# A change to a kernel

A Trainium2 kernel in raw Bass. Each change is traced through the code before it is run; then its result is given, and at the end why.

## The inputs

From the reference program:

~~~python
kernel_name = 'mk_adj_preln_d1_adj_r2_1b1718'
_drawn_inputs = setup_inputs
def setup_inputs(seed: int=0):
    np.random.seed(seed)
    _w = jnp.asarray
    def _rec_inputs():
        import jax
        import jax.numpy as jnp
        _gk = jax.random.key(seed)
        x = -0.0001538 + 1 * jax.random.normal(jax.random.fold_in(_gk, 1), (128, 128, 384), jnp.float32)
        _a = jax.random.bernoulli(jax.random.fold_in(_gk, 2), 0.125, (128, 128, 128))
        _a = jnp.logical_or(_a, jnp.swapaxes(_a, -1, -2))
        _a = jnp.logical_or(_a, jnp.eye(128, dtype=bool))
        adj = _a
        return (x, adj)
    x, adj = _rec_inputs()
    def _L0_gnn_setup():
        import jax, jax.numpy as jnp
        import numpy as np
        B, S, H = (4, 1024, 384)
        NUM_HEADS = 6
        HEAD_SIZE = H // NUM_HEADS
        NEG = -9000000000000000.0
        def _heads(x):
            b, s, _ = x.shape
            return x.reshape(b, s, NUM_HEADS, HEAD_SIZE).transpose(0, 2, 1, 3)
        key = jax.random.key(seed)
        ks = jax.random.split(key, 10)
        seq_inputs = jax.random.normal(ks[0], (B, S, H), dtype=jnp.float32)
        gm = jax.random.randint(ks[1], (B, S, S), 0, 2) > 0
        graph_mask = gm | jnp.eye(S, dtype=bool)[None]
        sc = 1.0 / np.sqrt(H)
        Wq = jax.random.normal(ks[2], (H, H), dtype=jnp.float32) * sc
        bq = jnp.zeros((H,), dtype=jnp.float32)
        Wk = jax.random.normal(ks[3], (H, H), dtype=jnp.float32) * sc
        bk = jnp.zeros((H,), dtype=jnp.float32)
        Wv = jax.random.normal(ks[4], (H, H), dtype=jnp.float32) * sc
        bv = jnp.zeros((H,), dtype=jnp.float32)
        Wf = jax.random.normal(ks[5], (H, H), dtype=jnp.float32) * sc
        bf = jnp.zeros((H,), dtype=jnp.float32)
        return {'seq_inputs': seq_inputs, 'Wq': Wq, 'bq': bq, 'Wk': Wk, 'bk': bk, 'Wv': Wv, 'bv': bv, 'Wf': Wf, 'bf': bf, 'graph_mask': graph_mask}
    _L0_gnn_all = _L0_gnn_setup()
    _L0_gnn_in = {k: v for k, v in _L0_gnn_all.items() if k in ('Wq', 'bq', 'Wk', 'bk', 'Wv', 'bv', 'Wf', 'bf')}
    del _L0_gnn_all
    return {'x': x, 'adj': adj, 'L0_gnn_Wq': _L0_gnn_in['Wq'], 'L0_gnn_bq': _L0_gnn_in['bq'], 'L0_gnn_Wk': _L0_gnn_in['Wk'], 'L0_gnn_bk': _L0_gnn_in['bk'], 'L0_gnn_Wv': _L0_gnn_in['Wv'], 'L0_gnn_bv': _L0_gnn_in['bv'], 'L0_gnn_Wf': _L0_gnn_in['Wf'], 'L0_gnn_bf': _L0_gnn_in['bf']}
def setup_inputs(seed=0):
    import zlib
    import numpy as np
    out = dict(_drawn_inputs(seed))
    spreads = {'L0_gnn_bq': (0.0, 0.8),
     'L0_gnn_bk': (0.0, 0.8),
     'L0_gnn_bv': (0.0, 0.1),
     'L0_gnn_bf': (0.0, 0.1)}
    factors = {}
    for name, (base, spread) in spreads.items():
        noise = np.random.default_rng([zlib.crc32(name.encode()), seed]).standard_normal(out[name].shape)
        drawn = base * np.exp(spread * noise) if base else spread * noise
        out[name] = jnp.asarray(drawn.astype(out[name].dtype))
    for name, factor in factors.items():
        out[name] = (out[name] * factor).astype(out[name].dtype)
    return out
~~~

## The kernel

This version passes the check below. Parts that the changes do not touch are left out, as marked.

~~~python
from contextlib import ExitStack
import concourse.bass as bass
from concourse import mybir
F32 = mybir.dt.float32
F16 = mybir.dt.float16
I32 = mybir.dt.int32
U8 = mybir.dt.uint8
ALU = mybir.AluOpType
ACT = mybir.ActivationFunctionType
AX = mybir.AxisListType
GRAPHS, NODES, FEAT = 128, 128, 384
HEADS, HEAD = 6, 64
PAIRS = HEADS // 2
KT = FEAT // 128
GROUP = 4
COLS = GROUP * NODES
DUOS = GRAPHS // 2
RING = 4
NEG = -9000000000000000.0
EPS = 1e-5
SCALE = 1.0 / HEAD ** 0.5
LOAD, STATS, NORM, TURN, AHEAD, VALUES = 7, 6, 5, 4, 2, 1
CONTEXT, LATE = 2, 3
EXPONENT = 0x7F800000
TOP = 16.0
# ... lines 26 to 31 stand in the diff
        def sb(name, shape, dt=F32):
            return ctx.enter_context(nc.sbuf_tensor(name, shape, dt))
        def ps(name, shape):
# ... lines 35 to 38 left out
        w_hi = {n: sb(f"w_hi_{n}", [128, KT, FEAT], F16) for n in "qkvf"}
        w_lo = {n: sb(f"w_lo_{n}", [128, KT, FEAT], F16) for n in "qkvf"}
# ... lines 41 to 44 left out
        out_bias = sb("out_bias", [128, FEAT])
# ... lines 46 to 54 left out
        unscale = sb("unscale", [128, 2])
# ... lines 56 to 61 left out
        x_res = sb("x_res", [128, RING, 2, FEAT])
        adj_in = sb("adj_in", [128, 2, GROUP, NODES], U8)
        mask = sb("mask", [128, 2, NODES])
# ... lines 65 to 70 left out
        ht = sb("ht", [128, 2, 2, 2 * KT, 2 * NODES], F16)
        q_hi = sb("q_hi", [128, 2, PAIRS, COLS], F16)
        q_lo = sb("q_lo", [128, 2, PAIRS, COLS], F16)
        k_hi = sb("k_hi", [128, 2, PAIRS, COLS], F16)
        k_lo = sb("k_lo", [128, 2, PAIRS, COLS], F16)
        v_hi = sb("v_hi", [128, RING, 2, FEAT], F16)
        v_lo = sb("v_lo", [128, RING, 2, FEAT], F16)
        s = sb("s", [128, 2, 2, HEADS, NODES])
        neg_max = sb("neg_max", [128, 2, 2, HEADS])
        sums = sb("sums", [128, 2, 2, HEADS])
        inv_sums = sb("inv_sums", [128, 2, 2, HEADS])
        parts = sb("parts", [128, 2, 2, 2, HEADS * NODES], F16)
        pt = sb("pt", [128, 2, 2, 2 * HEADS, NODES], F16)
        ct_hi = sb("ct_hi", [128, 2, 2, PAIRS, NODES], F16)
        ct_lo = sb("ct_lo", [128, 2, 2, PAIRS, NODES], F16)
        y = sb("y", [128, 2, FEAT])
        ps_s = ps("ps_s", [128, 2, 2, 512])
        ps_qk = [ps(f"ps_qk{i}", [128, COLS]) for i in range(2)]
        ps_m = ps("ps_m", [128, 2, 512])
# ... lines 90 to 107 left out
        xr_loaded = [sem(f"xr_loaded{r}") for r in range(RING)]
        adj_loaded = [sem(f"adj_loaded{p}") for p in range(2)]
# ... lines 110 to 119 left out
        qk_out = sem("qk_out")
        v_ps = sem("v_ps")
        v_hi_ready = sem("v_hi_ready")
        v_ready = sem("v_ready")
        mask_ready = sem("mask_ready")
        scores_ps = sem("scores_ps")
        masked = sem("masked")
        max_ready = sem("max_ready")
        exp_done = sem("exp_done")
        inv_ready = sem("inv_ready")
        probs_ready = sem("probs_ready")
        parts_hi = sem("parts_hi")
        parts_lo = sem("parts_lo")
        turned = [[sem(f"turned{b}{i}") for i in range(2)] for b in range(2)]
        ct_ps = sem("ct_ps")
        ct_hi_ready = sem("ct_hi_ready")
        ct_lo_ready = sem("ct_lo_ready")
        proj_ps = sem("proj_ps")
        xb_ready = sem("xb_ready")
        y_ready = sem("y_ready")
        stored = [sem(f"stored{i}") for i in range(2)]
        def valid(u):
            return not isinstance(u, int) or 0 <= u < DUOS
# ... lines 143 to 157 stand in the diff
        adj_rows = adj.rearrange("g q k -> q g k")
        block = ctx.enter_context(nc.Block())
        @block.sync
        def _(sp):
            def load_weight(n, w):
                sp.dma_start(w_raw[n][:, :, :], w.rearrange("(k p) n -> p k n", p=128)).then_inc(w_loaded[n], 16)
            def weights(t):
# ... lines 165 to 177 left out
            def slot(t, k):
                static = isinstance(t, int)
                if valid(t + LOAD):
                    u, r = t + LOAD, (k + LOAD) % RING
                    if static and t < FIRST:
                        wait(sp, h_ready, u - RING + 1)
                    else:
                        wait(sp, h_lo_ready, t + TURN + 1)
                    sp.dma_start(x_in[:, r, :, :], x_rows[:, bass.ds(2 * u, 2), :]).then_inc(x_loaded[r], 16)
                def store_first():
# ... lines 188 to 195 stand in the diff
                        if static:
                            wait(sp, h_lo_ready, u + 1)
                            wait(sp, v_ps, 2 * t + 2)
                            wait(sp, qk_ps, 3 * t + 6 if t >= 0 else 0)
                        sp.dma_start_transpose(ht[:, ((k + TURN) % RING) // 2, (k + TURN) % 2, :, :].rearrange("p a (g n) -> p (a g) n", g=2),
                                               h_parts[:, b, :, :].rearrange("p a n -> p (a n)")).then_inc(h_turned[b], 16)
                def load_residual():
                    if valid(t):
                        if not static or t >= FIRST:
                            wait(sp, parts_lo, 2 * t - 1)
                        sp.dma_start(x_res[:, k, :, :], x_rows[:, bass.ds(2 * t, 2), :]).then_inc(xr_loaded[k], 16)
                def turn_first():
                    if valid(t - 1):
                        if static:
                            wait(sp, parts_lo, 2 * t - 1)
                        sp.dma_start_transpose(pt[:, (k - 1) % 2, 0, :, :], parts[:, (k - 1) % 2, 0, :, :].rearrange("p a n -> p (a n)")
                                               ).then_inc(turned[(k - 1) % 2][0], 16)
                def store_second():
# ... lines 214 to 246 stand in the diff
        def _(pe):
            mm = nc.tensor.matmul
            def split_product(psum, parts_a, parts_b, inc):
                todo = [(a, b, i) for i in range(KT) for a, b in ((0, 0), (0, 1), (1, 0))]
                for n, (a, b, i) in enumerate(todo):
                    last = mm(psum, parts_a[a](i), parts_b[b](i), start=n == 0, stop=n == len(todo) - 1)
                last.then_inc(*inc)
            def output_bias():
                pe.wait_ge(bv_ready, 1)
                pe.wait_ge(w_loaded["f"], 16)
                for i in range(KT):
                    last = mm(ps_s[:, 0, 0, 0:FEAT], bv_wide[:, i, :], w_raw["f"][:, i, :], start=i == 0, stop=i == KT - 1)
                last.then_inc(ob_ps, 1)
            def weights(t):
                if t == -4:
                    pe.wait_ge(largest_ready, 1)
                    nc.tensor.transpose(ps_s[0:4, 0, 1, 0:128], largest[:, :], ident[:, :]).then_inc(largest_ps, 1)
                if t == -3:
                    pe.wait_ge(diagonal_ready, 1)
# ... lines 266 to 271 stand in the diff
                    if not valid(t + AHEAD):
                        return
                    tile = 3 * (k % 2) + i
                    wn, pair = "qk"[TILE[tile][0]], TILE[tile][1]
                    group, at = 1 - k // 2, slice(pair * 128, (pair + 1) * 128)
# ... lines 277 to 285 left out
                def values(i):
# ... lines 287 to 289 left out
                    ku = (k + VALUES) % RING
                    if i == 0:
                        wait(pe, ct_lo_ready, t - 2)
                        if static and u == 0:
# ... lines 294 to 319 stand in the diff
                    at = (k % 2) * 2 + i
                    cols = slice(at * NODES, (at + 1) * NODES)
                    wait(pe, masked, 2 * (t - 1) + 1 + i)
                    if i == 0 and k % 2 == 0:
                        wait(pe, qk_out, 3 * t + 6)
# ... lines 325 to 380 stand in the diff
                values(0)
# ... lines 382 to 393 stand in the diff
            def upper_weights():
                act.wait_ge(scale_ready, 1)
                for n in "qkvf":
                    i = "qkvf".index(n)
                    activation(w_hi[n][:, :, :], w_raw[n][:, :, :], ACT.Copy, scale=w_scale[:, i:i + 1]
                               ).then_inc(w_hi_ready, 1)
            def weights(t):
                if t == -3:
                    upper_weights()
            def slot(t, k):
# ... lines 404 to 415 left out
                def v_upper(i):
                    u = t + VALUES
                    if not valid(u):
                        return
                    wait(act, v_ps, 2 * u + 1 + i)
                    wait(act, ct_ps, u - RING + 1)
                    activation(v_hi[:, (k + VALUES) % RING, i, :], ps_m[:, i, 0:FEAT], ACT.Copy).then_inc(v_hi_ready, 1)
                def exponentials(i, odd, u=t - 1, b=(k - 1) % 2):
                    if not valid(u):
                        return
                    if odd == 0:
                        wait(act, max_ready, 2 * u + 1 + i)
                    for hd in range(odd * PAIRS, (odd + 1) * PAIRS):
                        last = activation(s[:, b, i, hd, :], s[:, b, i, hd, :], ACT.Exp,
                                          bias=neg_max[:, b, i, hd:hd + 1], accum_out=sums[:, b, i, hd:hd + 1])
                    if odd == 1:
                        last.then_inc(exp_done, 1)
                def upper_context():
                    u = t - LATE
# ... lines 435 to 448 stand in the diff
                               ACT.Copy).then_inc(ct_hi_ready, 1)
                def upper_probs(i):
                    u = t - 1
                    if not valid(u):
                        return
                    wait(act, probs_ready, 2 * u + 1 + i)
                    b = (k - 1) % 2
                    wait(act, turned[b][i], 8 * (u - b))
                    activation(parts[:, (k - 1) % 2, i, 0, :], s[:, (k - 1) % 2, i, :, :].rearrange("p h n -> p (h n)"),
                               ACT.Copy).then_inc(parts_hi, 1)
                def norm(i):
# ... lines 460 to 465 left out
                    last = activation(h[:, b, :, i, :], x_in[:, r, i, :].rearrange("p (a n) -> p a n", a=KT), ACT.Relu,
                                      bias=shift[:, b, i, 1:2], scale=rstd[:, b, i, 1:2])
                    if i == 1:
                        last.then_inc(h_ready, 1)
                def upper_h():
                    u, b = t + NORM, (k + NORM) % 2
                    if not valid(u):
                        return
                    wait(act, h_ready, u + 1)
# ... lines 475 to 496 stand in the diff
                exponentials(0, 1)
                exponentials(1, 0)
                qk_upper(1)
                exponentials(1, 1)
                v_upper(0)
                upper_probs(0)
                norm(0)
                qk_upper(2)
                upper_probs(1)
# ... lines 506 to 512 stand in the diff
            scalar = nc.vector.tensor_scalar
            def low_weights(names):
                for n in names:
                    i = "qkvf".index(n)
                    dve.wait_ge(w_hi_ready, i + 1)
                    nc.vector.scalar_tensor_tensor(out=w_lo[n][:, :, :], in0=w_raw[n][:, :, :],
                                                   scalar=w_scale[:, i:i + 1], in1=w_hi[n][:, :, :],
                                                   op0=ALU.mult, op1=ALU.subtract).then_inc(w_lo_ready, 1)
# ... lines 521 to 574 left out
            def slot(t, k):
                static = isinstance(t, int)
                def residual(i, u=t - LATE):
                    if not valid(u):
                        return
# ... lines 580 to 591 stand in the diff
                                                   in1=x_res[:, ku, i, :], op0=ALU.mult, op1=ALU.add
                                                   ).then_inc(y_ready, 1)
                def qk_lower(i):
                    if not valid(t + AHEAD):
                        return
                    which, pair = TILE[3 * (k % 2) + i]
# ... lines 598 to 603 left out
                def reciprocals(i, u=t - 1, b=(k - 1) % 2):
                    if not valid(u):
                        return
                    wait(dve, exp_done, 2 * u + 1 + i)
                    nc.vector.reciprocal(inv_sums[:, b, i, :], sums[:, b, i, :]).then_inc(inv_ready, 1)
# ... lines 609 to 618 left out
                def maxima(i, u, b):
                    if not valid(u):
                        return
                    wait(dve, masked, 2 * u + 1 + i)
                    nc.vector.tensor_reduce(neg_max[:, b, i, :], s[:, b, i, :, :], AX.X, ALU.max,
                                            negate=True).then_inc(max_ready, 1)
# ... lines 625 to 633 left out
                def spread_done():
                    if valid(t + STATS):
                        wait(dve, bn_done, 2 * (t + STATS) + 2)
                def mean_and_variance():
                    if not valid(t + STATS):
                        return
# ... lines 640 to 651 stand in the diff
                        return
                    b = (k - LATE) % 2
                    wait(dve, ct_hi_ready, u + 1)
                    tt(ct_lo[:, b, :, :, :].rearrange("p g a n -> p g (a n)"), ps_m[:, :, 0:FEAT],
                       ct_hi[:, b, :, :, :].rearrange("p g a n -> p g (a n)"), ALU.subtract).then_inc(ct_lo_ready, 1)
                def lower_probs(i):
                    u = t - 1
                    if not valid(u):
                        return
                    wait(dve, parts_hi, 2 * u + 1 + i)
                    tt(parts[:, (k - 1) % 2, i, 1, :], s[:, (k - 1) % 2, i, :, :].rearrange("p h n -> p (h n)"),
                       parts[:, (k - 1) % 2, i, 0, :],
                       ALU.subtract).then_inc(parts_lo, 1)
                def lower_v(i):
                    u = t + VALUES
                    if not valid(u):
                        return
                    wait(dve, v_hi_ready, 2 * u + 1 + i)
# ... lines 670 to 724 stand in the diff
                qk_lower(0)
                reciprocals(0)
                spread()
                spread_done()
                residual(0)
# ... lines 730 to 732 left out
                lower_v(0)
                lower_probs(0)
                qk_lower(2)
                lower_probs(1)
                lower_v(1)
# ... lines 738 to 744 stand in the diff
            nc.gpsimd.memset(ones[:, :], 1.0).then_inc(pool_const, 1)
            nc.gpsimd.memset(minus_half[:, :], -0.5).then_inc(pool_const, 1)
# ... lines 747 to 752 left out
            def weights(t):
# ... lines 754 to 757 left out
            def slot(t, k):
# ... lines 759 to 778 left out
                def wait_for_mask():
                    if valid(t):
                        if k % 2 == 0:
                            wait(pool, adj_loaded[k // 2], 4 * (t - k) + 16)
                        wait(pool, masked, 2 * t)
                def mask_of():
                    if not valid(t):
                        return
                    nc.gpsimd.tensor_scalar(mask[:, :, :], adj_in[:, k // 2, 2 * (k % 2):2 * (k % 2) + 2, :], -NEG, NEG,
                                            ALU.mult, ALU.add).then_inc(mask_ready, 1)
# ... lines 789 to 804 left out
                def normalised(i):
                    u, b = t - 1, (k - 1) % 2
                    if not valid(u):
                        return
                    wait(pool, inv_ready, 2 * u + 1 + i)
                    nc.gpsimd.tensor_tensor(s[:, b, i, :, :], s[:, b, i, :, :],
                                            inv_sums[:, b, i, :].unsqueeze(2).to_broadcast([128, HEADS, NODES]),
# ... lines 812 to 824 stand in the diff
                wait_for_mask()
                normalised(0)
# ... lines 827 to 833 stand in the diff
    import concourse.bacc as _bacc
    from concourse import mybir as _mybir
# ... lines 836 to 847 left out
~~~

## The check

Each version is built for the chip and then run in the instruction-level simulator with its race detector on. The run must end, and the outputs must be finite and agree with the reference within bounds. A version can fail by a data race, a semaphore race, a deadlock, NaN or inf, wrong values, a read of memory that it has not written, or a refusal by the build. The simulator fills memory that was never written with NaN and refuses most reads of bytes that still belong to an earlier tile. The race detector takes semaphore waits and drains, with what follows from them, as order. Queue order serves between TensorE's matmuls and transposes, except in the row-tile case below; on another engine it does not order a compute instruction's write after an earlier compute instruction's read, whatever the distance. It also counts as data races, when nothing orders them, two engines on one PSUM bank and 32-partition quadrant, reads included; two matmuls from different row tiles of one tiling mode into one bank and quadrant; and two Pool instructions in which different Q7 cores both read or both write the same 16 partitions, the cores being counted from each operand's start partition. A wait on an engine's compute instruction covers its earlier compute instructions. Most reads of SBUF or PSUM bytes last written under another tensor's name are refused, padding included.

## Change 1, to the kernel above

~~~diff
--- before.py
+++ after.py
@@ -26,6 +26,7 @@
 TINY = 2.0 ** -100
 FIRST, LOOP_END = 4, 56
 ENDING = DUOS - 2
+IN_PLACE = DUOS - RING
 def graph_attention(nc, x, adj, Wq, bq, Wk, bk, Wv, bv, Wf, bf, out):
     ctx = ExitStack()
     with ctx:
@@ -143,15 +144,16 @@
         def wait(eng, semaphore, value):
             if not isinstance(value, int) or value > 0:
                 eng.wait_ge(semaphore, value)
-        def slots(eng, slot, weights=lambda t: None):
+        def slots(eng, slot, ending, weights=lambda t: None):
             for t in range(-LOAD, FIRST):
                 weights(t)
                 slot(t, t % RING)
             with eng.Fori(FIRST, LOOP_END - RING + 1, RING) as base:
                 for i in range(RING):
                     slot(base + i, i)
-            for t in range(LOOP_END, DUOS + LATE):
+            for t in range(LOOP_END, ENDING):
                 slot(t, t % RING)
+            ending()
         TILE = [(0, 0), (1, 0), (1, 1), (0, 1), (1, 2), (0, 2)]
         x_rows = x.rearrange("g n f -> n g f")
         out_rows = out.rearrange("g n f -> n g f")
@@ -188,8 +190,7 @@
                     if valid(t - LATE):
                         wait(sp, y_ready, 2 * (t - LATE) + 1)
                         sp.dma_start(out_rows[:, bass.ds(2 * (t - LATE), 1), :].rearrange("n g f -> n (g f)"),
-                                     x_res[:, (k - LATE) % RING, 0, :] if static and t - LATE >= ENDING else y[:, 0, :]
-                                     ).then_inc(stored[0], 16)
+                                     y[:, 0, :]).then_inc(stored[0], 16)
                 def turn_h():
                     if valid(t + TURN):
                         u, b = t + TURN, (k + TURN) % 2
@@ -214,33 +215,52 @@
                     if valid(t - LATE):
                         wait(sp, y_ready, 2 * (t - LATE) + 2)
                         sp.dma_start(out_rows[:, bass.ds(2 * (t - LATE) + 1, 1), :].rearrange("n g f -> n (g f)"),
-                                     x_res[:, (k - LATE) % RING, 1, :] if static and t - LATE >= ENDING else y[:, 1, :]
-                                     ).then_inc(stored[1], 16)
+                                     y[:, 1, :]).then_inc(stored[1], 16)
                 def turn_second():
                     if valid(t - 1):
                         if static:
                             wait(sp, parts_lo, 2 * t)
                         sp.dma_start_transpose(pt[:, (k - 1) % 2, 1, :, :], parts[:, (k - 1) % 2, 1, :, :].rearrange("p a n -> p (a n)")
                                                ).then_inc(turned[(k - 1) % 2][1], 16)
-                if static and t > ENDING:
-                    load_residual()
-                    turn_first()
-                    turn_second()
-                    store_first()
-                    store_second()
-                else:
-                    store_first()
-                    turn_h()
-                    load_residual()
-                    turn_first()
-                    store_second()
-                    turn_second()
+                store_first()
+                turn_h()
+                load_residual()
+                turn_first()
+                store_second()
+                turn_second()
                 if k % 2 == 0 and valid(t + 2) and (not static or t >= -2):
                     at = 1 - k // 2
                     wait(sp, mask_ready, t)
                     sp.dma_start(adj_in[:, at, :, :], adj_rows[:, bass.ds(2 * t + GROUP, GROUP), :]
                                  ).then_inc(adj_loaded[at], 16)
-            slots(sp, slot, weights)
+            def ending():
+                def load_residual(u):
+                    wait(sp, y_ready, 2 * (u - RING) + 2)
+                    sp.dma_start(x_res[:, u % RING, :, :], x_rows[:, 2 * u:2 * u + 2, :]).then_inc(xr_loaded[u % RING], 16)
+                def turn(i, u):
+                    wait(sp, parts_lo, 2 * u + 1 + i)
+                    sp.dma_start_transpose(pt[:, u % 2, i, :, :], parts[:, u % 2, i, :, :].rearrange("p a n -> p (a n)")
+                                           ).then_inc(turned[u % 2][i], 16)
+                def store(i, u):
+                    wait(sp, y_ready, 2 * u + 1 + i)
+                    sp.dma_start(out_rows[:, 2 * u + i, :], x_res[:, u % RING, i, :] if u >= IN_PLACE else y[:, i, :]
+                                 ).then_inc(stored[i], 16)
+                load_residual(62)
+                store(0, 59)
+                turn(0, 61)
+                store(1, 59)
+                load_residual(63)
+                turn(1, 61)
+                turn(0, 62)
+                turn(1, 62)
+                store(0, 60)
+                store(1, 60)
+                turn(0, 63)
+                turn(1, 63)
+                for u in range(61, DUOS):
+                    for i in range(2):
+                        store(i, u)
+            slots(sp, slot, ending, weights)
             for i in range(2):
                 sp.wait_ge(stored[i], 16 * DUOS)
         @block.tensor
@@ -266,6 +286,31 @@
                     mm(ps_s[:, 0, 1, 128:132], ones[0:4, :], diagonal[:, :], start=True, stop=True).then_inc(power_ps, 1)
                     output_bias()
             pe.wait_ge(pool_const, 6)
+            def value_product(to, i, ku, inc):
+                at = slice(i * NODES, (i + 1) * NODES)
+                split_product(to, [lambda n: ht[:, ku // 2, ku % 2, n, at], lambda n: ht[:, ku // 2, ku % 2, KT + n, at]],
+                              [lambda n: w_hi["v"][:, n, :], lambda n: w_lo["v"][:, n, :]], inc)
+            def projection_product(to, i, b, inc):
+                split_product(to, [lambda n: ct_hi[:, b, i, n, :], lambda n: ct_lo[:, b, i, n, :]],
+                              [lambda n: w_hi["f"][:, n, :], lambda n: w_lo["f"][:, n, :]], inc)
+            def score_products(i, group, cols):
+                for pair in range(PAIRS):
+                    for n, (a, b) in enumerate(((q_hi, k_hi), (q_hi, k_lo), (q_lo, k_hi))):
+                        for odd in range(2):
+                            rows = slice(odd * HEAD, (odd + 1) * HEAD)
+                            last = mm(ps_s[:, i, odd, pair * NODES:(pair + 1) * NODES], a[rows, group, pair, cols],
+                                      b[rows, group, pair, cols], start=n == 0, stop=n == 2)
+                last.then_inc(scores_ps, 1)
+            def context_products(to, i, ku):
+                for pair in range(PAIRS):
+                    at = slice(pair * NODES, (pair + 1) * NODES)
+                    for n, (a, b) in enumerate(((v_hi, 0), (v_lo, 0), (v_hi, HEADS))):
+                        for odd in range(2):
+                            rows = slice(odd * HEAD, (odd + 1) * HEAD)
+                            f = (2 * pair + odd) * HEAD
+                            last = mm(to[rows, at], a[:, ku, i, f:f + HEAD],
+                                      pt[:, ku % 2, i, b + odd * PAIRS + pair, :], start=n == 0, stop=n == 2)
+                return last
             def slot(t, k):
                 static = isinstance(t, int)
                 def qk_tile(i):
@@ -294,26 +339,19 @@
                             wait(pe, w_lo_ready, 3)
                     else:
                         wait(pe, y_ready, 2 * (t - LATE) + 1)
-                    at = slice(i * NODES, (i + 1) * NODES)
-                    split_product(ps_m[:, i, 0:FEAT],
-                                  [lambda n: ht[:, ku // 2, ku % 2, n, at], lambda n: ht[:, ku // 2, ku % 2, KT + n, at]],
-                                  [lambda n: w_hi["v"][:, n, :], lambda n: w_lo["v"][:, n, :]], (v_ps, 1))
+                    value_product(ps_m[:, i, 0:FEAT], i, ku, (v_ps, 1))
                 def projection(i):
                     u = t - LATE
                     if not valid(u):
                         return
                     to, b = ps_m[:, 1 - i, 0:FEAT], (k - LATE) % 2
-                    if static and u >= ENDING:
-                        to = ps_s[:, i, 0, 0:FEAT] if u == ENDING else ps_qk[i][:, 0:FEAT]
-                        wait(pe, ct_lo_ready, 2 * u - ENDING + 1 + i)
-                    elif i == 0:
+                    if i == 0:
                         wait(pe, ct_lo_ready, u + 1)
                         if static and u == 0:
                             wait(pe, w_lo_ready, 4)
                     elif valid(t + VALUES):
                         wait(pe, v_ready, 2 * (t + VALUES) + 1)
-                    split_product(to, [lambda n: ct_hi[:, b, i, n, :], lambda n: ct_lo[:, b, i, n, :]],
-                                  [lambda n: w_hi["f"][:, n, :], lambda n: w_lo["f"][:, n, :]], (proj_ps, 1))
+                    projection_product(to, i, b, (proj_ps, 1))
                 def scores(i):
                     if not valid(t):
                         return
@@ -325,56 +363,18 @@
                     if static and t == 0 and i == 0:
                         wait(pe, ob_ready, 1)
                         wait(pe, unscale_ready, 3)
-                    for pair in range(PAIRS):
-                        for n, (a, b) in enumerate(((q_hi, k_hi), (q_hi, k_lo), (q_lo, k_hi))):
-                            for odd in range(2):
-                                rows = slice(odd * HEAD, (odd + 1) * HEAD)
-                                last = mm(ps_s[:, i, odd, pair * NODES:(pair + 1) * NODES], a[rows, k // 2, pair, cols],
-                                          b[rows, k // 2, pair, cols], start=n == 0, stop=n == 2)
-                    last.then_inc(scores_ps, 1)
+                    score_products(i, k // 2, cols)
                 def context(i, u, ku):
                     if not valid(u):
                         return
-                    final = static and u >= ENDING
-                    to = ps_m[:, i, :]
-                    if final:
-                        to = ps_qk[i] if u == ENDING else ps_s[:, i, 1, :]
                     wait(pe, turned[ku % 2][i], 8 * (u - ku % 2) + 16)
-                    if final:
-                        wait(pe, v_ready, 2 * u + 2)
-                    elif i == 1:
-                        if valid(t + VALUES):
-                            wait(pe, v_ready, 2 * (t + VALUES) + 2)
-                        else:
-                            wait(pe, v_ready, 2 * u + 2)
-                            wait(pe, y_ready, 2 * (t - LATE) + 1)
+                    if i == 1:
+                        wait(pe, v_ready, 2 * (t + VALUES) + 2)
                     else:
                         wait(pe, y_ready, 2 * (t - LATE) + 2)
-                    for pair in range(PAIRS):
-                        at = slice(pair * NODES, (pair + 1) * NODES)
-                        for n, (a, b) in enumerate(((v_hi, 0), (v_lo, 0), (v_hi, HEADS))):
-                            for odd in range(2):
-                                rows = slice(odd * HEAD, (odd + 1) * HEAD)
-                                f = (2 * pair + odd) * HEAD
-                                last = mm(to[rows, at], a[:, ku, i, f:f + HEAD],
-                                          pt[:, ku % 2, i, b + odd * PAIRS + pair, :], start=n == 0, stop=n == 2)
-                    if i == 0 or final:
+                    last = context_products(ps_m[:, i, :], i, ku)
+                    if i == 0:
                         last.then_inc(ct_ps, 1)
-                if static and t >= ENDING:
-                    scores(0)
-                    scores(1)
-                if static and t == DUOS:
-                    context(0, ENDING, ENDING % RING)
-                    context(1, ENDING, ENDING % RING)
-                    projection(0)
-                    projection(1)
-                    return
-                if static and t > DUOS:
-                    context(0, t - 2, (k - 2) % RING)
-                    projection(0)
-                    context(1, t - 2, (k - 2) % RING)
-                    projection(1)
-                    return
                 qk_tile(0)
                 qk_tile(1)
                 projection(0)
@@ -382,12 +382,60 @@
                 qk_tile(2)
                 values(1)
                 projection(1)
-                if not static or t < ENDING:
-                    scores(0)
-                    scores(1)
+                scores(0)
+                scores(1)
                 context(1, t - CONTEXT, (k - CONTEXT) % RING)
                 context(0, t - CONTEXT, (k - CONTEXT) % RING)
-            slots(pe, slot, weights)
+            def ending():
+                def scores(i, u):
+                    wait(pe, masked, 2 * (u - 1) + 1 + i)
+                    if i == 0 and u == ENDING:
+                        wait(pe, qk_out, 6 * DUOS // 2)
+                    at = (u % 2) * 2 + i
+                    score_products(i, u % RING // 2, slice(at * NODES, (at + 1) * NODES))
+                def context(u):
+                    for i in (1, 0):
+                        wait(pe, turned[u % 2][i], 8 * (u - u % 2) + 16)
+                        last = context_products(ps_qk[i] if u == 62 else ps_m[:, i, :], i, u % RING)
+                        if i == 0:
+                            last.then_inc(ct_ps, 1)
+                scores(0, 62)
+                scores(1, 62)
+                wait(pe, ct_lo_ready, 60)
+                projection_product(ps_m[:, 1, 0:FEAT], 0, 59 % 2, (proj_ps, 1))
+                value_product(ps_m[:, 0, 0:FEAT], 0, 63 % RING, (v_ps, 1))
+                scores(0, 63)
+                projection_product(ps_qk[0][:, 0:FEAT], 1, 59 % 2, (proj_ps, 1))
+                value_product(ps_qk[1][:, 0:FEAT], 1, 63 % RING, (v_ps, 1))
+                scores(1, 63)
+                wait(pe, y_ready, 2 * 59 + 1)
+                wait(pe, v_ready, 2 * 63 + 1)
+                context(60)
+                wait(pe, ct_lo_ready, 61)
+                wait(pe, y_ready, 2 * 59 + 2)
+                projection_product(ps_qk[0][:, 0:FEAT], 0, 60 % 2, (proj_ps, 1))
+                wait(pe, v_ready, 2 * 63 + 2)
+                projection_product(ps_qk[1][:, 0:FEAT], 1, 60 % 2, (proj_ps, 1))
+                context(61)
+                wait(pe, y_ready, 2 * 60 + 2)
+                context(62)
+                wait(pe, ct_lo_ready, 62)
+                wait(pe, masked, 2 * 63 + 1)
+                for i in range(2):
+                    projection_product(ps_s[:, 0, i, 0:FEAT], i, 61 % 2, (proj_ps, 1))
+                wait(pe, ct_lo_ready, 63)
+                wait(pe, masked, 2 * 63 + 2)
+                projection_product(ps_s[:, 1, 0, 0:FEAT], 0, 62 % 2, (proj_ps, 1))
+                for i in range(2):
+                    wait(pe, turned[1][i], 8 * 62 + 16)
+                    context_products(ps_m[:, i, :], i, 63 % RING).then_inc(ct_ps, 1)
+                    if i == 0:
+                        projection_product(ps_s[:, 1, 1, 0:FEAT], 1, 62 % 2, (proj_ps, 1))
+                for i in range(2):
+                    wait(pe, ct_lo_ready, 64 + i)
+                    wait(pe, y_ready, 2 * 61 + 1 + i)
+                    projection_product(ps_s[:, 0, i, 0:FEAT], i, 63 % 2, (proj_ps, 1))
+            slots(pe, slot, ending, weights)
         @block.scalar
         def _(act):
             activation = nc.scalar.activation
@@ -435,14 +483,6 @@
                     if not valid(u):
                         return
                     b = (k - LATE) % 2
-                    if static and u >= ENDING:
-                        for i in range(2):
-                            wait(act, ct_ps, 2 * u - ENDING + 1 + i)
-                            wait(act, proj_ps, 2 * u - 2)
-                            activation(ct_hi[:, b, i, :, :].rearrange("p a n -> p (a n)"),
-                                       ps_qk[i][:, 0:FEAT] if u == ENDING else ps_s[:, i, 1, 0:FEAT],
-                                       ACT.Copy).then_inc(ct_hi_ready, 1)
-                        return
                     wait(act, ct_ps, u + 1)
                     wait(act, proj_ps, 2 * u - 2)
                     activation(ct_hi[:, b, :, :, :].rearrange("p g a n -> p g (a n)"), ps_m[:, :, 0:FEAT],
@@ -475,22 +515,6 @@
                     wait(act, h_turned[b], 8 * (u - b))
                     activation(h_parts[:, b, 0, :], h[:, b, :, :, :].rearrange("p a g n -> p (a g n)"), ACT.Copy
                                ).then_inc(h_hi_ready, 1)
-                if static and t >= ENDING:
-                    if t == ENDING:
-                        upper_context()
-                        exponentials(0, 0)
-                        exponentials(0, 1)
-                    exponentials(1, 0)
-                    exponentials(1, 1)
-                    if t > ENDING:
-                        upper_context()
-                    upper_probs(0)
-                    v_upper(0)
-                    exponentials(0, 0, t, k % 2)
-                    exponentials(0, 1, t, k % 2)
-                    v_upper(1)
-                    upper_probs(1)
-                    return
                 upper_context()
                 exponentials(0, 0)
                 qk_upper(0)
@@ -506,7 +530,58 @@
                 v_upper(1)
                 norm(1)
                 upper_h()
-            slots(act, slot, weights)
+            def ending():
+                def upper_context(u):
+                    wait(act, ct_ps, u + 1)
+                    wait(act, proj_ps, 2 * u - 2)
+                    if u == 62:
+                        for i in range(2):
+                            last = activation(ct_hi[:, u % 2, i, :, :].rearrange("p a n -> p (a n)"), ps_qk[i][:, 0:FEAT], ACT.Copy)
+                    else:
+                        last = activation(ct_hi[:, u % 2, :, :, :].rearrange("p g a n -> p g (a n)"), ps_m[:, :, 0:FEAT], ACT.Copy)
+                    last.then_inc(ct_hi_ready, 1)
+                def last_upper_context(i):
+                    wait(act, ct_ps, 64 + i)
+                    wait(act, proj_ps, 2 * 61 + 2)
+                    activation(ct_hi[:, 1, i, :, :].rearrange("p a n -> p (a n)"), ps_m[:, i, 0:FEAT], ACT.Copy
+                               ).then_inc(ct_hi_ready, 1)
+                def exponentials(i, u):
+                    wait(act, max_ready, 2 * u + 1 + i)
+                    for hd in range(HEADS):
+                        last = activation(s[:, u % 2, i, hd, :], s[:, u % 2, i, hd, :], ACT.Exp,
+                                          bias=neg_max[:, u % 2, i, hd:hd + 1], accum_out=sums[:, u % 2, i, hd:hd + 1])
+                    last.then_inc(exp_done, 1)
+                def upper_probs(i, u):
+                    wait(act, probs_ready, 2 * u + 1 + i)
+                    wait(act, turned[u % 2][i], 8 * (u - u % 2))
+                    activation(parts[:, u % 2, i, 0, :], s[:, u % 2, i, :, :].rearrange("p h n -> p (h n)"), ACT.Copy
+                               ).then_inc(parts_hi, 1)
+                def v_upper(i):
+                    wait(act, v_ps, 2 * 63 + 1 + i)
+                    wait(act, ct_ps, 60)
+                    activation(v_hi[:, 63 % RING, i, :], ps_m[:, 0, 0:FEAT] if i == 0 else ps_qk[1][:, 0:FEAT], ACT.Copy
+                               ).then_inc(v_hi_ready, 1)
+                upper_context(59)
+                exponentials(0, 61)
+                exponentials(1, 61)
+                upper_probs(0, 61)
+                v_upper(0)
+                exponentials(0, 62)
+                upper_probs(1, 61)
+                exponentials(1, 62)
+                v_upper(1)
+                upper_context(60)
+                upper_probs(0, 62)
+                upper_probs(1, 62)
+                exponentials(0, 63)
+                exponentials(1, 63)
+                upper_context(61)
+                upper_probs(0, 63)
+                upper_probs(1, 63)
+                upper_context(62)
+                last_upper_context(0)
+                last_upper_context(1)
+            slots(act, slot, ending, weights)
         @block.vector
         def _(dve):
             tt = nc.vector.tensor_tensor
@@ -580,12 +655,6 @@
                     wait(dve, proj_ps, 2 * u + 1 + i)
                     if i == 0:
                         wait(dve, xb_ready, u + 1)
-                    if static and u >= ENDING:
-                        to = x_res[:, u % RING, i, :]
-                        nc.vector.scalar_tensor_tensor(out=to, in0=ps_s[:, i, 0, 0:FEAT] if u == ENDING else ps_qk[i][:, 0:FEAT],
-                                                       scalar=unscale[:, 1:2], in1=to, op0=ALU.mult, op1=ALU.add
-                                                       ).then_inc(y_ready, 1)
-                        return
                     wait(dve, stored[i], 16 * u)
                     ku = u % RING if static else (k - LATE) % RING
                     nc.vector.scalar_tensor_tensor(out=y[:, i, :], in0=ps_m[:, 1 - i, 0:FEAT], scalar=unscale[:, 1:2],
@@ -640,12 +709,6 @@
                     b = (k + STATS) % 2
                     for i in range(2):
                         nc.vector.bn_aggr(moments[:, b, i, :], stats[:, b, i, :]).then_inc(moments_ready, 1)
-                def last_lower_context(i, u):
-                    b = u % 2
-                    wait(dve, ct_hi_ready, 2 * u - ENDING + 1 + i)
-                    tt(ct_lo[:, b, i, :, :].rearrange("p a n -> p (a n)"),
-                       ps_qk[i][:, 0:FEAT] if u == ENDING else ps_s[:, i, 1, 0:FEAT],
-                       ct_hi[:, b, i, :, :].rearrange("p a n -> p (a n)"), ALU.subtract).then_inc(ct_lo_ready, 1)
                 def lower_context():
                     u = t - LATE
                     if not valid(u):
@@ -670,55 +733,6 @@
                     tt(v_lo[:, (k + VALUES) % RING, i, :], ps_m[:, i, 0:FEAT], v_hi[:, (k + VALUES) % RING, i, :],
                        ALU.subtract).then_inc(v_ready, 1)
                 now, last = k % 2, (k - 1) % 2
-                if static and t >= DUOS:
-                    if t == DUOS:
-                        reciprocals(1)
-                        lower_context()
-                        lower_probs(0)
-                        lower_probs(1)
-                        for i in range(2):
-                            last_lower_context(i, ENDING)
-                        residual(0)
-                        residual(1)
-                    elif t == DUOS + 1:
-                        for i in range(2):
-                            last_lower_context(i, DUOS - 1)
-                            residual(i)
-                    else:
-                        residual(0)
-                        residual(1)
-                    return
-                if static and t >= ENDING:
-                    if t == ENDING:
-                        masked_scores(1, t - 1, last)
-                        maxima(1, t - 1, last)
-                        lower_context()
-                        reciprocals(0)
-                        masked_scores(0, t, now)
-                        maxima(0, t, now)
-                        residual(0)
-                        reciprocals(1)
-                        lower_v(0)
-                        masked_scores(1, t, now)
-                        lower_probs(0)
-                        maxima(1, t, now)
-                        lower_v(1)
-                        reciprocals(0, t, now)
-                        residual(1)
-                        lower_probs(1)
-                        return
-                    reciprocals(1)
-                    lower_context()
-                    masked_scores(0, t, now)
-                    maxima(0, t, now)
-                    lower_probs(0)
-                    masked_scores(1, t, now)
-                    maxima(1, t, now)
-                    reciprocals(0, t, now)
-                    residual(0)
-                    lower_probs(1)
-                    residual(1)
-                    return
                 masked_scores(1, t - 1, last)
                 lower_context()
                 maxima(1, t - 1, last)
@@ -738,7 +752,90 @@
                 residual(1)
                 masked_scores(0, t, now)
                 maxima(0, t, now)
-            slots(dve, slot, weights)
+            def ending():
+                def masked_scores(i, u):
+                    wait(dve, scores_ps, 2 * u + 1 + i)
+                    wait(dve, mask_ready, u + 1)
+                    wait(dve, parts_lo, 2 * u - 3 + i)
+                    nc.vector.scalar_tensor_tensor(
+                        out=s[:, u % 2, i, :, :], in0=ps_s[:, i, :, 0:PAIRS * NODES], scalar=unscale[:, 0:1],
+                        in1=mask[:, i:i + 1, :].to_broadcast([128, HEADS, NODES]),
+                        op0=ALU.mult, op1=ALU.add).then_inc(masked, 1)
+                def maxima(i, u):
+                    wait(dve, masked, 2 * u + 1 + i)
+                    nc.vector.tensor_reduce(neg_max[:, u % 2, i, :], s[:, u % 2, i, :, :], AX.X, ALU.max,
+                                            negate=True).then_inc(max_ready, 1)
+                def reciprocals(i, u):
+                    wait(dve, exp_done, 2 * u + 1 + i)
+                    nc.vector.reciprocal(inv_sums[:, u % 2, i, :], sums[:, u % 2, i, :]).then_inc(inv_ready, 1)
+                def lower_context(u):
+                    wait(dve, ct_hi_ready, u + 1)
+                    if u == 62:
+                        for i in range(2):
+                            last = tt(ct_lo[:, u % 2, i, :, :].rearrange("p a n -> p (a n)"), ps_qk[i][:, 0:FEAT],
+                                      ct_hi[:, u % 2, i, :, :].rearrange("p a n -> p (a n)"), ALU.subtract)
+                    else:
+                        last = tt(ct_lo[:, u % 2, :, :, :].rearrange("p g a n -> p g (a n)"), ps_m[:, :, 0:FEAT],
+                                  ct_hi[:, u % 2, :, :, :].rearrange("p g a n -> p g (a n)"), ALU.subtract)
+                    last.then_inc(ct_lo_ready, 1)
+                def last_lower_context(i):
+                    wait(dve, ct_hi_ready, 64 + i)
+                    tt(ct_lo[:, 1, i, :, :].rearrange("p a n -> p (a n)"), ps_m[:, i, 0:FEAT],
+                       ct_hi[:, 1, i, :, :].rearrange("p a n -> p (a n)"), ALU.subtract).then_inc(ct_lo_ready, 1)
+                def lower_v(i):
+                    wait(dve, v_hi_ready, 2 * 63 + 1 + i)
+                    tt(v_lo[:, 63 % RING, i, :], ps_m[:, 0, 0:FEAT] if i == 0 else ps_qk[1][:, 0:FEAT],
+                       v_hi[:, 63 % RING, i, :], ALU.subtract).then_inc(v_ready, 1)
+                def lower_probs(i, u):
+                    wait(dve, parts_hi, 2 * u + 1 + i)
+                    tt(parts[:, u % 2, i, 1, :], s[:, u % 2, i, :, :].rearrange("p h n -> p (h n)"), parts[:, u % 2, i, 0, :],
+                       ALU.subtract).then_inc(parts_lo, 1)
+                def residual(i, u, product):
+                    wait(dve, proj_ps, 2 * u + 1 + i)
+                    wait(dve, xb_ready, u + 1)
+                    if u < IN_PLACE:
+                        wait(dve, stored[i], 16 * u)
+                    nc.vector.scalar_tensor_tensor(out=x_res[:, u % RING, i, :] if u >= IN_PLACE else y[:, i, :],
+                                                   in0=product[:, 0:FEAT], scalar=unscale[:, 1:2],
+                                                   in1=x_res[:, u % RING, i, :], op0=ALU.mult, op1=ALU.add
+                                                   ).then_inc(y_ready, 1)
+                masked_scores(1, 61)
+                maxima(1, 61)
+                lower_context(59)
+                reciprocals(0, 61)
+                masked_scores(0, 62)
+                maxima(0, 62)
+                reciprocals(1, 61)
+                masked_scores(1, 62)
+                maxima(1, 62)
+                residual(0, 59, ps_m[:, 1, :])
+                lower_v(0)
+                reciprocals(0, 62)
+                masked_scores(0, 63)
+                maxima(0, 63)
+                residual(1, 59, ps_qk[0])
+                reciprocals(1, 62)
+                masked_scores(1, 63)
+                maxima(1, 63)
+                lower_v(1)
+                lower_context(60)
+                residual(0, 60, ps_qk[0])
+                reciprocals(0, 63)
+                residual(1, 60, ps_qk[1])
+                reciprocals(1, 63)
+                lower_context(61)
+                lower_probs(0, 63)
+                lower_probs(1, 63)
+                lower_context(62)
+                residual(0, 61, ps_s[:, 0, 0, :])
+                residual(1, 61, ps_s[:, 0, 1, :])
+                last_lower_context(0)
+                residual(0, 62, ps_s[:, 1, 0, :])
+                last_lower_context(1)
+                residual(1, 62, ps_s[:, 1, 1, :])
+                residual(0, 63, ps_s[:, 0, 0, :])
+                residual(1, 63, ps_s[:, 0, 1, :])
+            slots(dve, slot, ending, weights)
         @block.gpsimd
         def _(pool):
             nc.gpsimd.memset(ident[:, :], 0.0).then_inc(pool_const, 1)
@@ -812,13 +909,6 @@
                                             ALU.mult).then_inc(probs_ready, 1)
                 if static and t < -1:
                     lower_h(t + TURN + 1, (k + TURN + 1) % 2)
-                if static and t >= ENDING:
-                    wait_for_mask()
-                    mask_of()
-                    normalised(0)
-                    normalised(1)
-                    biased_x()
-                    return
                 biased_x()
                 if not static or t >= 0:
                     lower_h(t + TURN, (k + TURN) % 2)
@@ -827,7 +917,42 @@
                 mask_of()
                 normalised(1)
                 factors()
-            slots(pool, slot, weights)
+            def ending():
+                def mask_of(u):
+                    if u % 2 == 0:
+                        wait(pool, adj_loaded[u % RING // 2], 4 * (u - u % RING) + 16)
+                    wait(pool, masked, 2 * u)
+                    nc.gpsimd.tensor_scalar(mask[:, :, :], adj_in[:, u % RING // 2, 2 * (u % 2):2 * (u % 2) + 2, :], -NEG, NEG,
+                                            ALU.mult, ALU.add).then_inc(mask_ready, 1)
+                def normalised(i, u):
+                    wait(pool, inv_ready, 2 * u + 1 + i)
+                    nc.gpsimd.tensor_tensor(s[:, u % 2, i, :, :], s[:, u % 2, i, :, :],
+                                            inv_sums[:, u % 2, i, :].unsqueeze(2).to_broadcast([128, HEADS, NODES]),
+                                            ALU.mult).then_inc(probs_ready, 1)
+                def lower_probs(i, u):
+                    wait(pool, parts_hi, 2 * u + 1 + i)
+                    nc.gpsimd.tensor_tensor(parts[:, u % 2, i, 1, :], s[:, u % 2, i, :, :].rearrange("p h n -> p (h n)"),
+                                            parts[:, u % 2, i, 0, :], ALU.subtract).then_inc(parts_lo, 1)
+                def biased_x(u):
+                    wait(pool, xr_loaded[u % RING], 4 * (u - u % RING) + 16)
+                    nc.gpsimd.tensor_tensor(x_res[:, u % RING, :, :], x_res[:, u % RING, :, :],
+                                            out_bias[:, :].unsqueeze(1).to_broadcast([128, 2, FEAT]), ALU.add
+                                            ).then_inc(xb_ready, 1)
+                mask_of(62)
+                normalised(0, 61)
+                normalised(1, 61)
+                mask_of(63)
+                lower_probs(0, 61)
+                normalised(0, 62)
+                lower_probs(1, 61)
+                normalised(1, 62)
+                lower_probs(0, 62)
+                lower_probs(1, 62)
+                normalised(0, 63)
+                normalised(1, 63)
+                for u in range(61, DUOS):
+                    biased_x(u)
+            slots(pool, slot, ending, weights)
 _INS = ["x", "adj"] + [f"L0_gnn_{n}" for n in ("Wq", "bq", "Wk", "bk", "Wv", "bv", "Wf", "bf")]
 def kernel(**inputs):
     import numpy as _np
~~~

### Trace

1. Hunks in order.
   - `IN_PLACE = 60`. `slots` runs static slots 56..61, then `ending()`.
   - SP: slot stores only from `y`; `ending` has loads 62/63, transposes 61..63, stores 59..63.
   - PE: helpers factored out; `ending` issues scores 62/63, values 63, contexts 60..63, projections 59..63, over ps_s, ps_qk, ps_m.
   - ACT: special cases removed; `ending` covers contexts 59..63, exponentials and probs 61..63, v 63.
   - DVE: same ranges, residuals 59..63, low probs only for 63.
   - Pool: mask 62/63, normalised 61..63, low probs 61/62 (new engine for these), biased_x 61..63.

2. Handover. Slot t=61 performs scores 61, values 62, context 59, projection 58, exponentials 60, probs 60, masked (0,61) and residual 58. Thus `ending` must start with masked (1,61), context split 59, projection 59 and values 63, and it does. Tiles `qk_tile` at t=61 reach u=63. The body of `biased_x` is not printed; `ending` starts at 61 and the passing slots must supply 59 and 60 (t-1 at t=61 would be 60). The adjacency for 62 is loaded at t=60 into index 1; `adj_loaded[1]` reaches 16·16=256, and the wait is 4·60+16=256.

3. Helpers. `score_products(i, u % RING // 2, ...)`: u=62 gives group 1, columns 0 and 1; u=63 gives group 1, columns 2 and 3, equal to the slot formulas. Even and odd row tiles go to ps_s banks `[i,0]` and `[i,1]`, so no row-tile clash. The wait `qk_out` 6·64//2=192 equals 3·62+6. Context pairs are completed one after another in a bank, so each `start` clears only finished groups.

4. PE buffers, first part. Projection (0,59) into ps_m[1] follows `ct_lo_ready` 60, so both context-59 banks were read. Value (0,63) takes ps_m[0]. Projection (1,59) takes ps_qk[0], value (1,63) takes ps_qk[1], both after `qk_out` 192. The qk evacuation lines are left out; the count is the total of 3·64 tiles. Scores (0,62) wait masked 123, (1,62) 124, (0,63) 125, (1,63) 126: each is the preceding reader of that ps_s half. Context 60 needs ps_m free: `y_ready` 119 is residual (0,59) on ps_m[1], `v_ready` 127 is `lower_v(0)` on ps_m[0].

5. PE, second part. Projection (0,60) into ps_qk[0] waits y 120; projection (1,60) into ps_qk[1] waits v_ready 128. Context 61 into ps_m follows ct_lo 61. Context 62 into both ps_qk follows y 122. Projections 61 into ps_s[0,*] follow masked 127. Projections 62 into ps_s[1,*] follow masked 128. Context 63 into ps_m follows ct_lo 62. Final projections into ps_s[0,i] follow y 123+i. Does `projection_product(... 1, 62 % 2 ...)` lack a wait? ct_lo 63 was taken before its partner and covers both i, because the two `tt` calls share one increment on the last. proj_ps runs 119,120,...,128 in the order the residuals expect.

6. ct buffers. `upper_context(u)` waits proj_ps 2u-2: for 61 it is 120 (projection 59 read buffer 1), for 62 it is 122 (projection 60 read buffer 0), and the last one waits 124. ct_ps: 60 after t=61, then 61, 62, 63, and 64, 65 for the split u=63. ct_hi_ready and ct_lo_ready go 60,61,62,63,64,65 with matching waits. DVE reads of ct_hi before ACT's overwrite lie behind the PE waits on ct_lo.

7. Does `parts_lo`, now raised by Pool and DVE, race? DVE raised 122 at (1,60). Pool's 123 waits parts_hi 123 ← probs_ready 123 ← inv_ready 123 ← DVE `reciprocals(0,61)`, later on the DVE queue than 122. Back to DVE: `lower_probs(0,63)` waits parts_hi 127 ← probs_ready 127 ← Pool `normalised(0,63)`, after Pool's 126. The increments are totally ordered, so this is clean. masked (0,62),(1,62),(0,63),(1,63) wait 121,122,123,124, the last readers of each s slot.

8. parts and pt. `upper_probs` waits turned 480, 496, 496 for u=61, 62, 63: turned[1] after 59 is 30·16=480, turned[0] after 60 is 31·16=496, turned[1] after 61 is 496. Could turn 62 overwrite pt[0] before context 60 reads it? Turn 62 ← parts_lo ← Pool ← parts_hi ← `upper_probs(0,62)`, queued after `upper_context(60)`, which waited ct_ps 61. That closes both pt and the PE's 496 wait against a later increment. Turn 61 sits likewise behind `upper_context(59)`, turn 63 behind `upper_context(61)`. All transposes are on SP only.

9. Small statistics. maxima (0,63) overwrites neg_max[1,0], after `reciprocals(0,61)` waited exp_done 123. sums[1,i] is rewritten by exponentials 63, behind maxima queued after reciprocals 61. inv_sums for 62 and 63 follow normalised 60 and 61 through masked's parts_lo waits. mask_of(62) waits masked 124, mask_of(63) 126. The same-engine read-then-write hazards on s are covered by these waits.

10. x_res and y. load 62 waits y 118 (both residuals 58); load 63 waits y 120 (both 59). Does the dropped parts_lo wait matter? It stood in for the residual, and y_ready is direct. biased_x waits: xr_loaded[1..3] at 256, the 16th load each. Residual 59 writes y after stored 944=16·59. Residuals 60..63 write x_res[0..3]; no later load touches them, and SP stores from x_res for u≥60. Final stored 1024 = 64 stores.

11. PSUM conflicts. v_upper(0) on ps_m[0] runs beside residual (0,59) on ps_m[1]; v_upper(1) on ps_qk[1] beside residual (1,59) on ps_qk[0]; last ct splits use one ps_m bank each while PE writes the other; residual (0,61) in ps_s[0,0] beside PE in ps_s[1,*]. All are different banks.

12. Deadlock run. DVE reaches residual (0,59): PE needs masked 124, already issued. rec(0,62) needs exp(0,62), after v_upper(0), after value (0,63): available. masked (0,63) needs parts_lo 123 from Pool: mask_of(63) needs masked 126, issued earlier; parts_hi 123 precedes. masked (1,63) needs 124: Pool's normalised (0,62) needs rec(0,62), earlier. lower_v(1), lower_context(60) need context 60, whose waits are y 119 and v 127. SP's load 63 wait (y 120) blocks turn(1,61), needed first by context 61: fine. Turns 63 stand after stores 60, with y 122 earlier. xb_ready 62 comes after normalised (1,63) ← inv 128, before the residual (0,61) on DVE. Final ct_lo 65 precedes residual (0,63). No cycle.

13. Legality. Pool `tensor_tensor` works on SBUF s and parts only, fp32 and fp16 into fp16; no PSUM. Integer indexing in stores gives [n, f] on both sides. Nothing new is read before a write.

14. The riskiest new access is the Pool-written low half of parts with the shared `parts_lo`, closed by `wait(pool, parts_hi, 2 * u + 1 + i)` and the inv_ready chain. Remaining risk lies in unprinted biased_x and qk_out lines. The forecast is a pass.

Verdict before the run: it passes the check (chance of passing: 84 in 100).

### Result

The version passed the check. It also gave the right result on a Trainium2 chip.

## Why change 1 passed

A near version deadlocked:

~~~text
DeadlockException: Deadlock detected!
simulate(): machine quiescent with 10 timeline(s) still parked — deadlock:
  The program has branches, so an instruction said to be still to come may never run.
  Core 0: PE is stuck at I-449 (EventSemaphore, just before kernel.py:278): bv_ready (Sem117) is 0 and must be >= 1. Nothing found on this core adds to it.
  Core 0: DVE is stuck at I-3802 (EventSemaphore, just before kernel.py:634): ob_ps (Sem118) is 0 and must be >= 1. PE I-452 (Matmult, kernel.py:278) would add 1, but comes 3 instructions after I-449, where PE is stuck.
[cut]
~~~

From that version to this one:

~~~diff
--- before.py
+++ after.py
@@ -953,5 +953,5 @@
                 for u in range(61, DUOS):
                     biased_x(u)
-            slots(pool, slot, ending)
+            slots(pool, slot, ending, weights)
 _INS = ["x", "adj"] + [f"L0_gnn_{n}" for n in ("Wq", "bq", "Wk", "bk", "Wv", "bv", "Wf", "bf")]
 def kernel(**inputs):
~~~

The change inserts `ending` ahead of `weights` in `def slots(eng, slot, ending, weights=lambda t: None)`. The startup work is easiest to lose here, because the default callback silently does nothing. The passing version calls `slots(pool, slot, ending, weights)`, and also passes `weights` in its other four calls, so each engine still runs its own `weights(t)` for t from -7 to 3.

The near version called `slots(pool, slot, ending)`. Pool's `weights` was defined but never emitted. The message says that `bv_ready` is 0, must be >= 1, and "Nothing found on this core adds to it". PE is stuck at `pe.wait_ge(bv_ready, 1)` in `output_bias`. DVE waits for `ob_ps`, which PE I-452 would raise, three instructions after I-449. The body of Pool's `weights` is left out, but the one-line difference shows that the missing increment depends on that callback. The rule comes from the code and the message: a wait needs an emitted increment, and the default emits none.

In the tail, the new split of low parts between Pool and DVE keeps one order: Pool's 123rd `parts_lo` increment depends on DVE's `reciprocals(0, 61)`, issued after its 122nd. DVE's later increments wait on Pool through `parts_hi` and `probs_ready`. The chip result is also right.

The trace in hindsight. Steps 7 and 12 decided the forecast: the `parts_lo` chain and the run through the ending, whose counts recount correctly. Step 13 is false: "works on SBUF s and parts only". Pool's `tensor_tensor` also reads `inv_sums` in `normalised`, and in `biased_x` reads `x_res` and `out_bias` and writes `x_res`; all are SBUF. Step 12 is wrong in one clause, that `lower_v(1)` needs context 60: it waits for `v_hi_ready` 128, which `v_upper(1)` raises after `v_ps` 128 and `ct_ps` 60, and context 60 would be `ct_ps` 61. That step's list of context 60's waits also omits `turned[0]`; neither slip makes a cycle. No step checked that the five calls still pass `weights` after the signature change, which is the place where the near version deadlocked. Step 2 guessed that slot 61 biases unit 60, and steps 2 and 4 rested on left-out lines of `biased_x` and the qk evacuation; the pass settles both doubts for this version.

To carry over. When a shared driver gains a parameter before an optional callback, check every engine's call for that callback, and match each startup wait with an increment that is still emitted.
